# A change to a kernel

A Trainium2 kernel in raw Bass. Each change is traced through the code before it is run; then its result is given, and at the end why.

## The inputs

From the reference program:

~~~python
kernel_name = 'mk_dlrm_tower_d1_rec_r8_9a555a'
~~~

The reference program's inputs, by name, type and shape:

~~~text
r_dense_x: float32 [512, 128]
ids: int32 [512, 26]
tbl_0: float32 [125000, 128]
tbl_1: float32 [1000, 128]
tbl_2: float32 [12500, 128]
tbl_3: float32 [12500, 128]
tbl_4: float32 [1250, 128]
tbl_5: float32 [1000, 128]
tbl_6: float32 [1250, 128]
tbl_7: float32 [12500, 128]
tbl_8: float32 [1000, 128]
tbl_9: float32 [1000, 128]
tbl_10: float32 [1000, 128]
tbl_11: float32 [1250, 128]
tbl_12: float32 [1000, 128]
tbl_13: float32 [1000, 128]
tbl_14: float32 [1000, 128]
tbl_15: float32 [12500, 128]
tbl_16: float32 [1000, 128]
tbl_17: float32 [12500, 128]
tbl_18: float32 [1250, 128]
tbl_19: float32 [1000, 128]
tbl_20: float32 [1250, 128]
tbl_21: float32 [12500, 128]
tbl_22: float32 [12500, 128]
tbl_23: float32 [1250, 128]
tbl_24: float32 [1250, 128]
tbl_25: float32 [1000, 128]
W_top1: float32 [479, 512]
b_top1: float32 [512]
W_top2: float32 [512, 256]
b_top2: float32 [256]
W_top3: float32 [256, 1]
~~~

## The kernel

This version passes the check below.

~~~python
from contextlib import ExitStack
import concourse.bass as bass
from concourse import mybir
P = 128
B = 512
D = 128
NTAB = 26
F = NTAB + 1
DENSE = NTAB
PAIRS = F * (F - 1) // 2
N1, N2 = 512, 256
TILES = B // P
S = 32
SLOTS = P // S
BANK = 512
HALF = S // 2
C1, C2 = N1 // P, N2 // P
LOOKUP = [1, 5, 8, 9, 10, 12, 13, 14, 16, 19, 25]
NL = len(LOOKUP)
FULL = 9
LATER_T = 1
VOC = 1000
VC = 8
VK = VOC // VC
VM = VK // 16 * 16
VD = 3
ACHUNKS = [2] * NL
ABEFORE = [sum(ACHUNKS[:_k]) for _k in range(NL + 1)]
AWAY = 2
RAW = 3
WARM = 12
ROWB = 3
RUN = 4
GATHER = [f for f in range(NTAB) if f not in LOOKUP] + LOOKUP[FULL:]
NGA = len(GATHER)
ORDER = GATHER + LOOKUP[:FULL] + [DENSE]
SLOT_OF = {f: n for n, f in enumerate(ORDER)}
GROUPS = [[4, 4, 4, 3, 2], [4, 4, 4, 3], [4, 4, 4, 3], [4, 4, 4, 2, 1]]
GROUP_AT = [(_t, _g, sum(GROUPS[_t][:_g]), _m) for _t in range(TILES) for _g, _m in enumerate(GROUPS[_t])]
FIRST = [sum(len(_g) for _g in GROUPS[:_t]) for _t in range(TILES + 1)]
GROUPS_AFTER = {1: [0], 2: [1], 3: [2], 4: [3, 4], 6: [5], 7: [6], 8: [7]}
def first_tile(k):
    return 0 if k < FULL else LATER_T
FI = F - 1
GSIZE = [3, 3, 3, 3, 3, 3, 4, 4]
GFROM = [sum(GSIZE[:_g]) for _g in range(len(GSIZE))]
GPITCH = [_a + _m for _a, _m in zip(GFROM, GSIZE)]
GAT = [sum(_m * _p for _m, _p in zip(GSIZE[:_g], GPITCH)) for _g in range(len(GSIZE) + 1)]
ZC = 3
ZK = GAT[-1] // ZC
assert ZK * ZC == GAT[-1] and ZK <= P and sum(GSIZE) == FI
AHALF = 5
JHALF = GFROM[AHALF]
def pair_rows():
    row = {(a, b): a * (2 * F - a - 1) // 2 + b - a - 1 for a in range(F) for b in range(a + 1, F)}
    out = [None] * (ZC * P)
    for g, size in enumerate(GSIZE):
        for m in range(size):
            j = GFROM[g] + m + 1
            for i in range(j):
                c, n = divmod(GAT[g] + m * GPITCH[g] + i, ZK)
                out[c * P + n] = row[tuple(sorted((ORDER[i], ORDER[j])))]
    return out
def build(nc, denseT_in, ids, ids_lookup, tables, W1, W2, b1, b2w3_in, y):
    fp32 = mybir.dt.float32
    fp32r = mybir.dt.float32r
    u32 = mybir.dt.uint32
    i32 = mybir.dt.int32
    i16 = mybir.dt.int16
    ALU = mybir.AluOpType
    ACT = mybir.ActivationFunctionType
    with ExitStack() as ctx:
        def sb(name, shape, dt=fp32):
            return ctx.enter_context(nc.sbuf_tensor(name, shape, dt))
        def ps(name, shape):
            return ctx.enter_context(nc.psum_tensor(name, shape, fp32))
        def sem(name):
            return ctx.enter_context(nc.semaphore(name))
        ids_sb = sb("ids_sb", [P, TILES, NTAB], i32)
        ids_bc = sb("ids_bc", [P, NL, B], i16)
        rows = sb("rows", [P, ROWB, NGA, D])
        ident = sb("ident", [P, P])
        ident_r = sb("ident_r", [P, P], fp32r)
        vnr_i = sb("vnr_i", [P, VC], i32)
        vnr = sb("vnr", [P, VC])
        table_raw = sb("table_raw", [VK, RAW, VC, D])
        table_hi = sb("table_hi", [VK, 2, VC, D], fp32r)
        table_lo = sb("table_lo", [VK, 2, VC, D], fp32r)
        onehot = sb("onehot", [VK, 2, VC, B], fp32r)
        away = sb("away", [VK, 2, AWAY, B])
        featT = sb("featT", [P, TILES, P // RUN, F, RUN])
        denseT = sb("denseT", [P, TILES, P])
        gramT = sb("gramT", [P, FI, S])
        z = sb("z", [P, 2, GAT[-1]])
        zT = sb("zT", [P, ZC, 2, P])
        w1 = sb("w1", [P, ZC + 1, N1])
        w2 = sb("w2", [P, C1, N2])
        b1c = sb("b1c", [P, C1])
        b2w3 = sb("b2w3", [P, 2, N2])
        h1T = sb("h1T", [P, 2, C1, P])
        h2b = sb("h2b", [P, N2])
        h2w = sb("h2w", [P, N2])
        y_sb = sb("y_sb", [P, TILES])
        ps_tp = [ps(f"ps_tp{i}", [P, 4, P]) for i in range(2)]
        ps_gram = ps("ps_gram", [P, 2, BANK])
        ps_z = ps("ps_z", [P, BANK // P, P])
        ps_h1 = [ps(f"ps_h1{i}", [P, TILES, P]) for i in range(2)]
        ps_h2_bank = ps("ps_h2", [P, BANK])
        vnr_ps = ps_h1[1][0:VK, 0, 0:VC]
        last_z = [ps_tp[0][:, 0, :], ps_z[:, 1, :], ps_gram[:, 0, 0:P]]
        ps_h2 = [ps_h2_bank[:, 0:N2]] * (TILES - 1) + [ps_tp[1][:, 0:2, :].rearrange("p a b -> p (a b)")]
        later_bank = [ps_h2_bank, ps_z[:, :, :].rearrange("d c p -> d (c p)")]
        table_bank = [ps_gram[:, k % 2, :] for k in range(FULL)] + later_bank
        ids_in = sem("ids_in")
        bc_in = [sem(f"bc_in_{i}") for i in range(3)]
        dense_in = sem("dense_in")
        dense_used = sem("dense_used")
        w1_in = sem("w1_in")
        w2_in = sem("w2_in")
        small_in = sem("small_in")
        raw_in = [sem(f"raw_in_{i}") for i in range(RAW)]
        ident_zero = sem("ident_zero")
        ident_ready = sem("ident_ready")
        ident_r_ready = sem("ident_r_ready")
        vnr_ready = sem("vnr_ready")
        vnr_copied = sem("vnr_copied")
        rows_in = [[sem(f"rows_in_{t}_{g}") for g in range(len(GROUPS[t]))] for t in range(TILES)]
        hi_done = sem("hi_done")
        lo_done = sem("lo_done")
        onehot_dve = sem("onehot_dve")
        away_done = sem("away_done")
        warm_done = sem("warm_done")
        onehot_act = sem("onehot_act")
        table_done = sem("table_done")
        table_used = sem("table_used")
        group_done = sem("group_done")
        group_used = sem("group_used")
        gram_done = sem("gram_done")
        gramT_done = sem("gramT_done")
        z_done = sem("z_done")
        z_act = sem("z_act")
        ztp_done = sem("ztp_done")
        zT_done = sem("zT_done")
        ztp_last = sem("ztp_last")
        zT_act = sem("zT_act")
        zT_dve = sem("zT_dve")
        h1_done = sem("h1_done")
        h1_relu = sem("h1_relu")
        h2_done = sem("h2_done")
        h2_biased = sem("h2_biased")
        y_ready = sem("y_ready")
        y_out = sem("y_out")
        def square(g):
            return gramT[:, GFROM[g]:GFROM[g] + GSIZE[g], 0:GPITCH[g]]
        def packed(t, g):
            return z[:, t % 2, GAT[g]:GAT[g + 1]].rearrange("p (j i) -> p j i", i=GPITCH[g])
        def bc_ready(k):
            return bc_in[min(k, 2)], 16
        block = ctx.enter_context(nc.Block())
        @block.sync
        def _(sp):
            def load_table(k):
                src = tables[LOOKUP[k]].rearrange("(k c) d -> k c d", c=VC)
                if k >= RAW:
                    sp.wait_ge(hi_done, k - RAW + 1)
                    sp.wait_ge(lo_done, k - RAW + 1)
                sp.dma_start(table_raw[0:VM, k % RAW], src[0:VM]).then_inc(raw_in[k % RAW], 16)
                sp.dma_start(table_raw[VM:VK, k % RAW], src[VM:VK]).then_inc(raw_in[k % RAW], 16)
            def spread_ids(a, b, sem):
                sp.dma_start(ids_bc[:, a:b, :].rearrange("p k b -> p (k b)"),
                             ids_lookup[:, a * B:b * B].broadcast_to([P, (b - a) * B])).then_inc(sem, 16)
            def load_w1(c):
                sp.dma_start(w1[:, c, :], W1[:, c, :]).then_inc(w1_in, 16)
            def load_w2(c):
                sp.dma_start(w2[:, 2 * c:2 * c + 2, :], W2[:, 2 * c:2 * c + 2, :]).then_inc(w2_in, 16)
            sp.dma_start(ids_sb[:, :, :], ids.rearrange("(p t) f -> p t f", t=TILES)).then_inc(ids_in, 16)
            spread_ids(0, 1, bc_in[0])
            load_table(0)
            spread_ids(1, 2, bc_in[1])
            load_table(1)
            spread_ids(2, NL, bc_in[2])
            load_table(2)
            sp.dma_start(denseT[:, :, :], denseT_in.rearrange("d (t p) -> d t p", p=P)).then_inc(dense_in, 16)
            for c in range(ZC + 1):
                load_table(RAW + c)
                load_w1(c)
            for c in range(C1 // 2):
                load_table(RAW + ZC + 1 + c)
                load_w2(c)
            sp.dma_start(b1c[:, :], b1).then_inc(small_in, 16)
            sp.dma_start(b2w3[:, :, :].rearrange("p a n -> p (a n)"), b2w3_in.broadcast_to([P, 2 * N2])).then_inc(small_in, 16)
            for k in range(RAW + ZC + 1 + C1 // 2, NL):
                load_table(k)
            sp.wait_ge(y_ready, TILES)
            with nc.allow_non_contiguous_dma(reason="four results of a sample row are 16 bytes"):
                sp.dma_start(y.rearrange("(p t) o -> p (t o)", t=TILES), y_sb[:, :]).then_inc(y_out, 16)
            sp.wait_ge(y_out, 16)
        @block.gpsimd
        def _(pool):
            nc.gpsimd.memset(ident[:, :], 0.0).then_inc(ident_zero, 1)
            nc.gpsimd.iota(vnr_i[:, :], pattern=[[1, VC]], base=0, channel_multiplier=VC).then_inc(vnr_ready, 1)
            pool.wait_ge(ident_zero, 1)
            nc.gpsimd.affine_select(out=ident[:, :], in_=ident[:, :], compare_op=ALU.not_equal, fill=1.0,
                                    base=0, pattern=[[-1, P]], channel_multiplier=1).then_inc(ident_ready, 1)
            pool.wait_ge(ids_in, 16)
            for t in range(TILES):
                if t >= ROWB:
                    pool.wait_ge(group_done, FIRST[t - ROWB + 1])
                for g, count in enumerate(GROUPS[t]):
                    at = sum(GROUPS[t][:g])
                    for n in range(at, at + count):
                        f = GATHER[n]
                        nc.gpsimd.indirect_dma_start(
                            out=rows[:, t % ROWB, n, :], out_offset=None, in_=tables[f],
                            in_offset=bass.IndirectOffsetOnAxis(ap=ids_sb[:, t, f:f + 1].bitcast(u32), axis=0),
                        ).then_inc(rows_in[t][g], 16)
        @block.tensor
        def _(pe):
            h2_thirds = ps_h2_bank[:, :].rearrange("p (c n) -> p c n", n=P)
            def keep_busy(count, bank=ps_z):
                for _ in range(count):
                    nc.tensor.matmul(bank[:, 0:ZC, :], ident_r[:, :],
                                     ident_r[:, :].rearrange("k (o p) -> k o p", o=1).broadcast_to([P, ZC, P]),
                                     start=True, stop=True)
            def lookup(k):
                if 2 <= k < FULL:
                    pe.wait_ge(table_used, k - 1)
                elif k == FULL + 1:
                    pe.wait_ge(zT_done, 1)
                at = first_tile(k) * P
                pe.wait_ge(hi_done, k + 1)
                for n in range(2 * VC):
                    part, c = (n // VC, n % VC) if k == 0 else (n % 2, n // 2)
                    if c in (0, VD) and part == 0:
                        pe.wait_ge(onehot_dve, 2 * k + c // VD + 1)
                    if c >= VC - ACHUNKS[k] and part == 0:
                        pe.wait_ge(onehot_act, ABEFORE[k + 1] - VC + c + 1)
                    if n == (VC if k == 0 else 1):
                        pe.wait_ge(lo_done, k + 1)
                    last = nc.tensor.matmul(table_bank[k][:, at:B], (table_hi, table_lo)[part][:, k % 2, c, :],
                                            onehot[:, k % 2, c, at:B], start=n == 0, stop=n == 2 * VC - 1)
                last.then_inc(table_done, 1)
            def transpose_group(n):
                t, g, at, m = GROUP_AT[n]
                if n >= 2:
                    pe.wait_ge(group_used, n - 1)
                pe.wait_ge(rows_in[t][g], 16 * m)
                for k in range(m):
                    last = nc.tensor.transpose(ps_tp[n % 2][:, k, :], rows[:, t % ROWB, at + k, :], ident[:, :])
                last.then_inc(group_done, 1)
            def gram(t, bank):
                if bank == 0:
                    pe.wait_ge(group_used, FIRST[t + 1])
                    pe.wait_ge(table_used, FULL if t < LATER_T else NL)
                    pe.wait_ge(dense_used, 1)
                    if t >= 1:
                        pe.wait_ge(gramT_done, t)
                for k in range(HALF):
                    for s in range(SLOTS):
                        p = s * S + bank * HALF + k
                        last = nc.tensor.matmul(ps_gram[s * S:s * S + FI, bank, k * FI:(k + 1) * FI], featT[:, t, p // RUN, 0:FI, p % RUN],
                                                featT[:, t, p // RUN, 1:F, p % RUN], start=True, stop=True, tile_position=(0, s * S))
                last.then_inc(gram_done, 1)
            def transpose_z(t):
                pe.wait_ge(z_done, t + 1)
                if t == 1:
                    pe.wait_ge(table_used, NL)
                if t >= 1:
                    pe.wait_ge(zT_done, t)
                for c in range(ZC):
                    last = nc.tensor.transpose(ps_z[0:ZK, c, :], z[:, t % 2, c * ZK:(c + 1) * ZK], ident[:, :])
                last.then_inc(ztp_done, 1)
            def transpose_last_z(c):
                t = TILES - 1
                if c == 0:
                    pe.wait_ge(z_act, AHALF)
                else:
                    pe.wait_ge(z_done, t + c)
                if c == 1:
                    pe.wait_ge(zT_done, t)
                nc.tensor.transpose(last_z[c][0:ZK], z[:, t % 2, c * ZK:(c + 1) * ZK], ident[:, :]).then_inc(ztp_last, 1)
            def layer1_dense(t, half):
                if t == 0:
                    pe.wait_ge(w1_in, 16 * (ZC + 1))
                    if half == 1:
                        pe.wait_ge(table_done, NL)
                else:
                    pe.wait_ge(h1_relu, C1 * (t - 1) + C1 // 2 * (half + 1))
                for n in range(C1 // 2):
                    m = slice((half * C1 // 2 + n) * P, (half * C1 // 2 + n + 1) * P)
                    nc.tensor.matmul(ps_h1[half][:, n, :], w1[:, ZC, m], denseT[:, t, :], start=n == 0, stop=False)
            def layer1_pairs(t, half, c):
                for n in range(C1 // 2):
                    m = slice((half * C1 // 2 + n) * P, (half * C1 // 2 + n + 1) * P)
                    last = nc.tensor.matmul(ps_h1[half][:, n, :], w1[0:ZK, c, m], zT[0:ZK, c, t % 2, :],
                                            start=False, stop=n == C1 // 2 - 1 and c == ZC - 1)
                if c == ZC - 1:
                    last.then_inc(h1_done, 1)
            def dense(t):
                layer1_dense(t, 0)
                layer1_dense(t, 1)
            def pairs(t, half):
                pe.wait_ge(zT_done, t + 1)
                for c in range(ZC):
                    layer1_pairs(t, half, c)
            def layer2(t):
                if t == 0:
                    pe.wait_ge(w2_in, 16 * C1 // 2)
                    pe.wait_ge(table_used, FULL + 1)
                elif t < TILES - 1:
                    pe.wait_ge(y_ready, t)
                else:
                    pe.wait_ge(group_used, FIRST[TILES])
                    nc.tensor.matmul(ps_h2[t], ident[:, :], b2w3[:, 0, :], start=True, stop=False)
                for c in range(C1):
                    pe.wait_ge(h1_relu, C1 * t + c + 1)
                    last = nc.tensor.matmul(ps_h2[t], h1T[:, t % 2, c, :], w2[:, c, :],
                                            start=c == 0 and t < TILES - 1, stop=c == C1 - 1)
                last.then_inc(h2_done, 1)
            pe.wait_ge(ident_r_ready, 1)
            keep_busy(WARM)
            pe.wait_ge(ident_ready, 1)
            for k in range(FULL):
                lookup(k)
                for n in GROUPS_AFTER.get(k, []):
                    transpose_group(n)
            gram(0, 0)
            lookup(FULL)
            transpose_group(FIRST[2] - 1)
            gram(0, 1)
            layer1_dense(0, 0)
            transpose_group(FIRST[2])
            transpose_z(0)
            pairs(0, 0)
            transpose_group(FIRST[2] + 1)
            lookup(FULL + 1)
            layer1_dense(0, 1)
            pairs(0, 1)
            gram(1, 0)
            layer2(0)
            transpose_group(FIRST[2] + 2)
            dense(1)
            gram(1, 1)
            transpose_group(FIRST[2] + 3)
            transpose_z(1)
            transpose_group(FIRST[3])
            pairs(1, 0)
            pairs(1, 1)
            gram(2, 0)
            layer2(1)
            transpose_group(FIRST[3] + 1)
            gram(2, 1)
            dense(2)
            transpose_z(2)
            transpose_group(FIRST[3] + 2)
            pairs(2, 0)
            pairs(2, 1)
            transpose_group(FIRST[3] + 3)
            layer2(2)
            dense(3)
            pe.wait_ge(y_ready, TILES - 1)
            keep_busy(4, h2_thirds)
            transpose_group(FIRST[3] + 4)
            t = TILES - 1
            gram(t, 0)
            gram(t, 1)
            keep_busy(6, h2_thirds)
            for c in range(ZC):
                transpose_last_z(c)
                if c == 1:
                    pe.wait_ge(zT_act, 1)
                    layer1_pairs(t, 0, 0)
                    layer1_pairs(t, 1, 0)
            for c in range(1, ZC):
                pe.wait_ge(zT_dve, c)
                for half in range(2):
                    layer1_pairs(t, half, c)
            layer2(t)
        @block.scalar
        def _(act):
            def split_hi(k):
                act.wait_ge(raw_in[k % RAW], 32 * (k // RAW + 1))
                if k >= 2:
                    act.wait_ge(table_done, k - 1)
                nc.scalar.copy(table_hi[:, k % 2], table_raw[:, k % RAW]).then_inc(hi_done, 1)
            def write_away(k):
                act.wait_ge(*bc_ready(k))
                if k >= 2:
                    act.wait_ge(onehot_act, ABEFORE[k - 1])
                at = first_tile(k) * P
                for a in range(ACHUNKS[k]):
                    c = VC - ACHUNKS[k] + a
                    nc.scalar.activation(away[:, k % 2, a, at:B], ids_bc[0:VK, k, at:B], ACT.Abs,
                                         scale=-1.0, bias=vnr[0:VK, c:c + 1]).then_inc(away_done, 1)
            def write_onehot(k):
                if k >= 2:
                    act.wait_ge(table_done, k - 1)
                at = first_tile(k) * P
                for a in range(ACHUNKS[k]):
                    act.wait_ge(away_done, ABEFORE[k] + a + 1)
                    nc.scalar.activation(onehot[:, k % 2, VC - ACHUNKS[k] + a, at:B], away[:, k % 2, a, at:B], ACT.Relu,
                                         scale=-1.0, bias=1.0).then_inc(onehot_act, 1)
            def copy_table(k):
                t = first_tile(k)
                act.wait_ge(table_done, k + 1)
                nc.scalar.copy(featT[:, t:TILES, :, SLOT_OF[LOOKUP[k]], :].rearrange("d t p r -> d (t p) r"),
                               table_bank[k][:, t * P:B].rearrange("d (p r) -> d p r", r=RUN)).then_inc(table_used, 1)
            def copy_dense():
                act.wait_ge(dense_in, 16)
                nc.scalar.copy(featT[:, :, :, SLOT_OF[DENSE], :].rearrange("d t p r -> d (t p) r"),
                               denseT[:, :, :].rearrange("d t (p r) -> d (t p) r", r=RUN)).then_inc(dense_used, 1)
            def copy_group(n):
                t, g, at, m = GROUP_AT[n]
                act.wait_ge(group_done, n + 1)
                nc.scalar.copy(featT[:, t, :, at:at + m, :].rearrange("d p f r -> d f p r"),
                               ps_tp[n % 2][:, 0:m, :].rearrange("d f (p r) -> d f p r", r=RUN)).then_inc(group_used, 1)
            def relu1(t, half):
                if t == 0:
                    act.wait_ge(small_in, 32)
                act.wait_ge(h1_done, 2 * t + half + 1)
                for n in range(half * C1 // 2, (half + 1) * C1 // 2):
                    nc.scalar.activation(h1T[:, t % 2, n, :], ps_h1[n // 2][:, n % 2, :], ACT.Relu,
                                         bias=b1c[:, n:n + 1]).then_inc(h1_relu, 1)
            act.wait_ge(vnr_copied, 1)
            nc.scalar.activation(away[:, 0, 0, 0:VC], vnr[0:VK, :], ACT.Abs).then_inc(warm_done, 1)
            act.wait_ge(warm_done, 1)
            write_away(0)
            split_hi(0)
            write_onehot(0)
            write_away(1)
            split_hi(1)
            for k in range(1, FULL):
                write_onehot(k)
                if k == 2:
                    copy_dense()
                write_away(k + 1)
                split_hi(k + 1)
                copy_table(k - 1)
                for n in GROUPS_AFTER.get(k - 1, []):
                    copy_group(n)
            write_onehot(FULL)
            copy_table(FULL - 1)
            for n in GROUPS_AFTER[FULL - 1]:
                copy_group(n)
            write_away(FULL + 1)
            split_hi(FULL + 1)
            write_onehot(FULL + 1)
            copy_table(FULL)
            copy_group(FIRST[2] - 1)
            copy_group(FIRST[2])
            relu1(0, 0)
            copy_group(FIRST[2] + 1)
            copy_table(FULL + 1)
            relu1(0, 1)
            copy_group(FIRST[2] + 2)
            copy_group(FIRST[2] + 3)
            copy_group(FIRST[3])
            relu1(1, 0)
            relu1(1, 1)
            copy_group(FIRST[3] + 1)
            copy_group(FIRST[3] + 2)
            relu1(2, 0)
            relu1(2, 1)
            copy_group(FIRST[3] + 3)
            copy_group(FIRST[3] + 4)
            t = TILES - 1
            act.wait_ge(gramT_done, t + 1)
            act.wait_ge(ztp_done, t - 1)
            for g in range(AHALF):
                nc.scalar.copy(packed(t, g), square(g)).then_inc(z_act, 1)
            act.wait_ge(ztp_last, 1)
            act.wait_ge(h1_done, 2 * (t - 1))
            nc.scalar.copy(zT[0:ZK, 0, t % 2, :], last_z[0][0:ZK]).then_inc(zT_act, 1)
            relu1(t, 0)
            relu1(t, 1)
        @block.vector
        def _(dve):
            def split_lo(k):
                dve.wait_ge(hi_done, k + 1)
                if k >= 2:
                    dve.wait_ge(table_done, k - 1)
                nc.vector.tensor_tensor(table_lo[:, k % 2], table_raw[:, k % RAW], table_hi[:, k % 2].bitcast(fp32),
                                        ALU.subtract).then_inc(lo_done, 1)
            def write_onehot(k, c):
                dve.wait_ge(*bc_ready(k))
                if k >= 2:
                    dve.wait_ge(table_done, k - 1)
                at = first_tile(k) * P
                end = VD if c == 0 else VC - ACHUNKS[k]
                part = [VK, end - c, B - at]
                nc.vector.tensor_tensor(
                    onehot[:, k % 2, c:end, at:B],
                    ids_bc[0:VK, k, at:B].rearrange("k (o b) -> k o b", o=1).broadcast_to(part),
                    vnr_ps[:, c:end].rearrange("k (c o) -> k c o", o=1).broadcast_to(part),
                    ALU.is_equal).then_inc(onehot_dve, 1)
            def table(k):
                write_onehot(k, 0)
                split_lo(k)
                write_onehot(k, VD)
            def transpose_gram(t, low=0, high=FI):
                dve.wait_ge(gram_done, 2 * (t + 1))
                if t >= 1:
                    dve.wait_ge(z_done, t)
                nc.vector.transpose(gramT[:, low:high, :],
                                    ps_gram[:, :, 0:HALF * FI].rearrange("p b (q j) -> p j b q", j=FI)[:, low:high]
                                    ).then_inc(gramT_done, 1)
            def pack_pairs(t, groups=range(len(GSIZE))):
                dve.wait_ge(gramT_done, min(t, TILES - 1) + (2 if t == TILES - 1 else 1))
                if t >= 2:
                    dve.wait_ge(ztp_done, t - 1)
                for g in groups:
                    last = nc.vector.tensor_copy(packed(t, g), square(g))
                last.then_inc(z_done, 1)
            def copy_zT(t):
                dve.wait_ge(ztp_done, t + 1)
                if t >= 2:
                    dve.wait_ge(h1_done, 2 * (t - 1))
                nc.vector.tensor_copy(zT[0:ZK, :, t % 2, :], ps_z[0:ZK, 0:ZC, :]).then_inc(zT_done, 1)
            def copy_last_zT(c):
                t = TILES - 1
                dve.wait_ge(ztp_last, c + 1)
                dve.wait_ge(h1_done, 2 * (t - 1))
                nc.vector.tensor_copy(zT[0:ZK, c, t % 2, :], last_z[c][0:ZK]).then_inc(zT_dve, 1)
            def finish(t):
                dve.wait_ge(h2_done, t + 1)
                if t == 0:
                    dve.wait_ge(small_in, 32)
                src = ps_h2[t]
                if t < TILES - 1:
                    if t >= 1:
                        dve.wait_ge(y_ready, t)
                    nc.vector.tensor_tensor(h2b[:, :], ps_h2[t], b2w3[:, 0, :], ALU.add).then_inc(h2_biased, 1)
                    dve.wait_ge(h2_biased, t + 1)
                    src = h2b[:, :]
                nc.vector.scalar_tensor_tensor(h2w[:, :], src, 0.0, b2w3[:, 1, :], op0=ALU.max, op1=ALU.mult,
                                               accum_out=y_sb[:, t:t + 1]).then_inc(y_ready, 1)
            dve.wait_ge(vnr_ready, 1)
            nc.vector.tensor_copy(vnr[:, :], vnr_i[:, :]).then_inc(vnr_copied, 1)
            nc.vector.tensor_copy(vnr_ps, vnr_i[0:VK, :]).then_inc(vnr_copied, 1)
            dve.wait_ge(ident_ready, 1)
            nc.vector.tensor_copy(ident_r[:, :], ident[:, :]).then_inc(ident_r_ready, 1)
            dve.wait_ge(vnr_copied, 2)
            write_onehot(0, 0)
            write_onehot(0, VD)
            split_lo(0)
            for k in range(1, FULL + 1):
                table(k)
            transpose_gram(0)
            pack_pairs(0)
            copy_zT(0)
            table(FULL + 1)
            finish(0)
            transpose_gram(1)
            pack_pairs(1)
            copy_zT(1)
            finish(1)
            transpose_gram(2)
            pack_pairs(2)
            copy_zT(2)
            finish(2)
            transpose_gram(TILES - 1, 0, JHALF)
            transpose_gram(TILES - 1, JHALF, FI)
            pack_pairs(TILES - 1, range(AHALF, AHALF + 2))
            pack_pairs(TILES - 1, range(AHALF + 2, len(GSIZE)))
            copy_last_zT(1)
            copy_last_zT(2)
            finish(TILES - 1)
_INS = ["denseT", "ids", "ids_lookup"] + [f"tbl_{i}" for i in range(NTAB)] + ["W1", "W2", "b1", "b2w3"]
def kernel(**inputs):
    import numpy as _np
    import concourse.bacc as _bacc
    from concourse import mybir as _mybir
    from concourse.bass_utils import run_bass_kernel_spmd as _run
    a = {name: _np.ascontiguousarray(value) for name, value in inputs.items()}
    a["denseT"] = a["r_dense_x"].reshape(P, TILES, D).transpose(2, 1, 0).reshape(D, B)
    by_feature = a["ids"].reshape(P, TILES, NTAB).transpose(2, 1, 0)[_np.array(LOOKUP)]
    a["ids_lookup"] = _np.ascontiguousarray(by_feature).view(_np.int16).reshape(1, NL * B, 2)[:, :, 0]
    rows = pair_rows()
    w1 = _np.zeros(((ZC + 1) * P, N1), _np.float32)
    kept = _np.array([n for n, r in enumerate(rows) if r is not None])
    w1[kept] = a["W_top1"][_np.array([r for r in rows if r is not None])]
    w1[ZC * P:] = a["W_top1"][PAIRS:]
    a["W1"] = w1.reshape(ZC + 1, P, N1).transpose(1, 0, 2)
    a["W2"] = a["W_top2"].reshape(C1, P, N2).transpose(1, 0, 2)
    a["b1"] = a["b_top1"].reshape(C1, P).T
    a["b2w3"] = _np.concatenate([a["b_top2"], a["W_top3"][:, 0]]).reshape(1, 2 * N2)
    nc = _bacc.Bacc("TRN2", target_bir_lowering=False, num_devices=1)
    arrays, aps = {}, []
    for name in _INS:
        x = _np.ascontiguousarray(a[name])
        arrays[f"in_{name}"] = x
        aps.append(nc.dram_tensor(f"in_{name}", x.shape, _mybir.dt.from_np(x.dtype), kind="ExternalInput").ap())
    y = nc.dram_tensor("out_y", (B, 1), _mybir.dt.float32, kind="ExternalOutput").ap()
    build(nc, aps[0], aps[1], aps[2], aps[3:3 + NTAB], *aps[3 + NTAB:], y)
    r = _run(nc, [arrays], core_ids=[0])
    return r.results[0]["out_y"]
~~~

## The check

Each version is built for the chip and then run in the instruction-level simulator with its race detector on. The run must end, and the outputs must be finite and agree with the reference within bounds. A version can fail by a data race, a semaphore race, a deadlock, NaN or inf, wrong values, a read of memory that it has not written, or a refusal by the build. The simulator fills memory that was never written with NaN and refuses most reads of bytes that still belong to an earlier tile.

## Change 1, to the kernel above

~~~diff
--- before.py
+++ after.py
@@ -38,7 +38,7 @@
 GROUPS = [[4, 4, 4, 3, 2], [4, 4, 4, 3], [4, 4, 4, 3], [4, 4, 4, 2, 1]]
 GROUP_AT = [(_t, _g, sum(GROUPS[_t][:_g]), _m) for _t in range(TILES) for _g, _m in enumerate(GROUPS[_t])]
 FIRST = [sum(len(_g) for _g in GROUPS[:_t]) for _t in range(TILES + 1)]
-GROUPS_AFTER = {1: [0], 2: [1], 3: [2], 4: [3, 4], 6: [5], 7: [6], 8: [7]}
+GROUPS_AFTER = {2: [0], 3: [1], 4: [2], 5: [3, 4], 6: [5], 7: [6], 8: [7]}
 def first_tile(k):
     return 0 if k < FULL else LATER_T
 FI = F - 1
@@ -83,6 +83,7 @@
         ident_r = sb("ident_r", [P, P], fp32r)
         vnr_i = sb("vnr_i", [P, VC], i32)
         vnr = sb("vnr", [P, VC])
+        ids_r = sb("ids_r", [P, TILES], fp32r)
         table_raw = sb("table_raw", [VK, RAW, VC, D])
         table_hi = sb("table_hi", [VK, 2, VC, D], fp32r)
         table_lo = sb("table_lo", [VK, 2, VC, D], fp32r)
@@ -109,10 +110,12 @@
         vnr_ps = ps_h1[1][0:VK, 0, 0:VC]
         last_z = [ps_tp[0][:, 0, :], ps_z[:, 1, :], ps_gram[:, 0, 0:P]]
         ps_h2 = [ps_h2_bank[:, 0:N2]] * (TILES - 1) + [ps_tp[1][:, 0:2, :].rearrange("p a b -> p (a b)")]
-        later_bank = [ps_h2_bank, ps_z[:, :, :].rearrange("d c p -> d (c p)")]
+        later_bank = [ps_h2_bank, ps_h1[0][:, :, :].rearrange("d t p -> d (t p)")]
         table_bank = [ps_gram[:, k % 2, :] for k in range(FULL)] + later_bank
         ids_in = sem("ids_in")
-        bc_in = [sem(f"bc_in_{i}") for i in range(3)]
+        bc_in = [sem(f"bc_in_{k}") for k in range(1, NL)]
+        ids_r_ready = sem("ids_r_ready")
+        first_ids = sem("first_ids")
         dense_in = sem("dense_in")
         dense_used = sem("dense_used")
         w1_in = sem("w1_in")
@@ -154,8 +157,11 @@
             return gramT[:, GFROM[g]:GFROM[g] + GSIZE[g], 0:GPITCH[g]]
         def packed(t, g):
             return z[:, t % 2, GAT[g]:GAT[g + 1]].rearrange("p (j i) -> p j i", i=GPITCH[g])
-        def bc_ready(k):
-            return bc_in[min(k, 2)], 16
+        def ids_ready(k):
+            return (first_ids, 1) if k == 0 else (bc_in[k - 1], 16)
+        def ids_of(k):
+            at = first_tile(k) * P
+            return ps_h1[0][0:VK, :, :].rearrange("k t p -> k (t p)") if k == 0 else ids_bc[0:VK, k, at:B]
         block = ctx.enter_context(nc.Block())
         @block.sync
         def _(sp):
@@ -166,31 +172,33 @@
                     sp.wait_ge(lo_done, k - RAW + 1)
                 sp.dma_start(table_raw[0:VM, k % RAW], src[0:VM]).then_inc(raw_in[k % RAW], 16)
                 sp.dma_start(table_raw[VM:VK, k % RAW], src[VM:VK]).then_inc(raw_in[k % RAW], 16)
-            def spread_ids(a, b, sem):
-                sp.dma_start(ids_bc[:, a:b, :].rearrange("p k b -> p (k b)"),
-                             ids_lookup[:, a * B:b * B].broadcast_to([P, (b - a) * B])).then_inc(sem, 16)
+            def spread_ids(k):
+                sp.dma_start(ids_bc[:, k, :], ids_lookup[:, k * B:(k + 1) * B].broadcast_to([P, B])).then_inc(bc_in[k - 1], 16)
             def load_w1(c):
                 sp.dma_start(w1[:, c, :], W1[:, c, :]).then_inc(w1_in, 16)
             def load_w2(c):
                 sp.dma_start(w2[:, 2 * c:2 * c + 2, :], W2[:, 2 * c:2 * c + 2, :]).then_inc(w2_in, 16)
             sp.dma_start(ids_sb[:, :, :], ids.rearrange("(p t) f -> p t f", t=TILES)).then_inc(ids_in, 16)
-            spread_ids(0, 1, bc_in[0])
             load_table(0)
-            spread_ids(1, 2, bc_in[1])
+            spread_ids(1)
             load_table(1)
-            spread_ids(2, NL, bc_in[2])
+            spread_ids(2)
             load_table(2)
+            spread_ids(3)
+            load_table(3)
+            spread_ids(4)
             sp.dma_start(denseT[:, :, :], denseT_in.rearrange("d (t p) -> d t p", p=P)).then_inc(dense_in, 16)
             for c in range(ZC + 1):
-                load_table(RAW + c)
+                load_table(RAW + 1 + c)
+                spread_ids(RAW + 2 + c)
                 load_w1(c)
             for c in range(C1 // 2):
-                load_table(RAW + ZC + 1 + c)
+                load_table(RAW + ZC + 2 + c)
+                spread_ids(RAW + ZC + 3 + c)
                 load_w2(c)
             sp.dma_start(b1c[:, :], b1).then_inc(small_in, 16)
             sp.dma_start(b2w3[:, :, :].rearrange("p a n -> p (a n)"), b2w3_in.broadcast_to([P, 2 * N2])).then_inc(small_in, 16)
-            for k in range(RAW + ZC + 1 + C1 // 2, NL):
-                load_table(k)
+            load_table(NL - 1)
             sp.wait_ge(y_ready, TILES)
             with nc.allow_non_contiguous_dma(reason="four results of a sample row are 16 bytes"):
                 sp.dma_start(y.rearrange("(p t) o -> p (t o)", t=TILES), y_sb[:, :]).then_inc(y_out, 16)
@@ -222,11 +230,15 @@
                     nc.tensor.matmul(bank[:, 0:ZC, :], ident_r[:, :],
                                      ident_r[:, :].rearrange("k (o p) -> k o p", o=1).broadcast_to([P, ZC, P]),
                                      start=True, stop=True)
+            def broadcast_first_ids():
+                pe.wait_ge(ids_r_ready, 1)
+                for t in range(TILES):
+                    last = nc.tensor.matmul(ps_h1[0][:, t, :], ids_r[:, t:t + 1].broadcast_to([P, P]), ident_r[:, :],
+                                            start=True, stop=True)
+                last.then_inc(first_ids, 1)
             def lookup(k):
                 if 2 <= k < FULL:
                     pe.wait_ge(table_used, k - 1)
-                elif k == FULL + 1:
-                    pe.wait_ge(zT_done, 1)
                 at = first_tile(k) * P
                 pe.wait_ge(hi_done, k + 1)
                 for n in range(2 * VC):
@@ -263,8 +275,6 @@
                 last.then_inc(gram_done, 1)
             def transpose_z(t):
                 pe.wait_ge(z_done, t + 1)
-                if t == 1:
-                    pe.wait_ge(table_used, NL)
                 if t >= 1:
                     pe.wait_ge(zT_done, t)
                 for c in range(ZC):
@@ -282,8 +292,7 @@
             def layer1_dense(t, half):
                 if t == 0:
                     pe.wait_ge(w1_in, 16 * (ZC + 1))
-                    if half == 1:
-                        pe.wait_ge(table_done, NL)
+                    pe.wait_ge(table_used, NL)
                 else:
                     pe.wait_ge(h1_relu, C1 * (t - 1) + C1 // 2 * (half + 1))
                 for n in range(C1 // 2):
@@ -299,14 +308,14 @@
             def dense(t):
                 layer1_dense(t, 0)
                 layer1_dense(t, 1)
-            def pairs(t, half):
+            def pairs(t):
                 pe.wait_ge(zT_done, t + 1)
-                for c in range(ZC):
-                    layer1_pairs(t, half, c)
+                for half in range(2):
+                    for c in range(ZC):
+                        layer1_pairs(t, half, c)
             def layer2(t):
                 if t == 0:
                     pe.wait_ge(w2_in, 16 * C1 // 2)
-                    pe.wait_ge(table_used, FULL + 1)
                 elif t < TILES - 1:
                     pe.wait_ge(y_ready, t)
                 else:
@@ -318,7 +327,9 @@
                                             start=c == 0 and t < TILES - 1, stop=c == C1 - 1)
                 last.then_inc(h2_done, 1)
             pe.wait_ge(ident_r_ready, 1)
-            keep_busy(WARM)
+            keep_busy(WARM // 2)
+            broadcast_first_ids()
+            keep_busy(WARM // 2)
             pe.wait_ge(ident_ready, 1)
             for k in range(FULL):
                 lookup(k)
@@ -328,24 +339,20 @@
             lookup(FULL)
             transpose_group(FIRST[2] - 1)
             gram(0, 1)
-            layer1_dense(0, 0)
-            transpose_group(FIRST[2])
+            lookup(FULL + 1)
             transpose_z(0)
-            pairs(0, 0)
-            transpose_group(FIRST[2] + 1)
-            lookup(FULL + 1)
-            layer1_dense(0, 1)
-            pairs(0, 1)
+            dense(0)
+            pairs(0)
             gram(1, 0)
             layer2(0)
-            transpose_group(FIRST[2] + 2)
+            for n in range(FIRST[2], FIRST[3] - 1):
+                transpose_group(n)
+            gram(1, 1)
             dense(1)
-            gram(1, 1)
-            transpose_group(FIRST[2] + 3)
+            transpose_group(FIRST[3] - 1)
             transpose_z(1)
+            pairs(1)
             transpose_group(FIRST[3])
-            pairs(1, 0)
-            pairs(1, 1)
             gram(2, 0)
             layer2(1)
             transpose_group(FIRST[3] + 1)
@@ -353,18 +360,14 @@
             dense(2)
             transpose_z(2)
             transpose_group(FIRST[3] + 2)
-            pairs(2, 0)
-            pairs(2, 1)
-            transpose_group(FIRST[3] + 3)
-            layer2(2)
-            dense(3)
-            pe.wait_ge(y_ready, TILES - 1)
-            keep_busy(4, h2_thirds)
-            transpose_group(FIRST[3] + 4)
+            pairs(2)
+            for n in range(FIRST[3] + 3, FIRST[4]):
+                transpose_group(n)
             t = TILES - 1
             gram(t, 0)
             gram(t, 1)
-            keep_busy(6, h2_thirds)
+            layer2(t - 1)
+            dense(t)
             for c in range(ZC):
                 transpose_last_z(c)
                 if c == 1:
@@ -384,13 +387,13 @@
                     act.wait_ge(table_done, k - 1)
                 nc.scalar.copy(table_hi[:, k % 2], table_raw[:, k % RAW]).then_inc(hi_done, 1)
             def write_away(k):
-                act.wait_ge(*bc_ready(k))
+                act.wait_ge(*ids_ready(k))
                 if k >= 2:
                     act.wait_ge(onehot_act, ABEFORE[k - 1])
                 at = first_tile(k) * P
                 for a in range(ACHUNKS[k]):
                     c = VC - ACHUNKS[k] + a
-                    nc.scalar.activation(away[:, k % 2, a, at:B], ids_bc[0:VK, k, at:B], ACT.Abs,
+                    nc.scalar.activation(away[:, k % 2, a, at:B], ids_of(k), ACT.Abs,
                                          scale=-1.0, bias=vnr[0:VK, c:c + 1]).then_inc(away_done, 1)
             def write_onehot(k):
                 if k >= 2:
@@ -431,7 +434,7 @@
             split_hi(1)
             for k in range(1, FULL):
                 write_onehot(k)
-                if k == 2:
+                if k == 5:
                     copy_dense()
                 write_away(k + 1)
                 split_hi(k + 1)
@@ -445,18 +448,16 @@
             write_away(FULL + 1)
             split_hi(FULL + 1)
             write_onehot(FULL + 1)
+            copy_group(FIRST[2] - 1)
             copy_table(FULL)
-            copy_group(FIRST[2] - 1)
-            copy_group(FIRST[2])
+            copy_table(FULL + 1)
             relu1(0, 0)
-            copy_group(FIRST[2] + 1)
-            copy_table(FULL + 1)
             relu1(0, 1)
-            copy_group(FIRST[2] + 2)
-            copy_group(FIRST[2] + 3)
-            copy_group(FIRST[3])
+            for n in range(FIRST[2], FIRST[3]):
+                copy_group(n)
             relu1(1, 0)
             relu1(1, 1)
+            copy_group(FIRST[3])
             copy_group(FIRST[3] + 1)
             copy_group(FIRST[3] + 2)
             relu1(2, 0)
@@ -482,16 +483,17 @@
                 nc.vector.tensor_tensor(table_lo[:, k % 2], table_raw[:, k % RAW], table_hi[:, k % 2].bitcast(fp32),
                                         ALU.subtract).then_inc(lo_done, 1)
             def write_onehot(k, c):
-                dve.wait_ge(*bc_ready(k))
+                dve.wait_ge(*ids_ready(k))
                 if k >= 2:
                     dve.wait_ge(table_done, k - 1)
                 at = first_tile(k) * P
                 end = VD if c == 0 else VC - ACHUNKS[k]
                 part = [VK, end - c, B - at]
+                row = vnr[0:VK, c:end] if k == 0 else vnr_ps[:, c:end]
                 nc.vector.tensor_tensor(
                     onehot[:, k % 2, c:end, at:B],
-                    ids_bc[0:VK, k, at:B].rearrange("k (o b) -> k o b", o=1).broadcast_to(part),
-                    vnr_ps[:, c:end].rearrange("k (c o) -> k c o", o=1).broadcast_to(part),
+                    ids_of(k).rearrange("k (o b) -> k o b", o=1).broadcast_to(part),
+                    row.rearrange("k (c o) -> k c o", o=1).broadcast_to(part),
                     ALU.is_equal).then_inc(onehot_dve, 1)
             def table(k):
                 write_onehot(k, 0)
@@ -539,16 +541,17 @@
             nc.vector.tensor_copy(vnr_ps, vnr_i[0:VK, :]).then_inc(vnr_copied, 1)
             dve.wait_ge(ident_ready, 1)
             nc.vector.tensor_copy(ident_r[:, :], ident[:, :]).then_inc(ident_r_ready, 1)
+            dve.wait_ge(ids_in, 16)
+            nc.vector.tensor_copy(ids_r[:, :], ids_sb[:, :, LOOKUP[0]]).then_inc(ids_r_ready, 1)
             dve.wait_ge(vnr_copied, 2)
             write_onehot(0, 0)
             write_onehot(0, VD)
             split_lo(0)
-            for k in range(1, FULL + 1):
+            for k in range(1, NL):
                 table(k)
             transpose_gram(0)
             pack_pairs(0)
             copy_zT(0)
-            table(FULL + 1)
             finish(0)
             transpose_gram(1)
             pack_pairs(1)
~~~

### Trace

1. Hunks in order.
- GROUPS_AFTER moves groups 0..4 one lookup later.
- New `ids_r` [P, 4] fp32r.
- `later_bank[1]` moves from ps_z to ps_h1[0].
- `bc_in` becomes ten semaphores; `ids_r_ready` and `first_ids` are new.
- `ids_of(0)` reads ps_h1[0]; other k read ids_bc.
- SP sends ids one feature at a time, interleaved with the tables.
- PE gains `broadcast_first_ids`. Waits on zT_done (lookup 10), table_used (transpose_z(1), layer2(0)) and table_done (layer1_dense) go; `table_used, NL` is added in layer1_dense(0).
- `pairs` takes both halves, the PE order changes, and the late keep_busy calls go with `y_ready, TILES - 1`.
- ACT: copy_dense at k == 5, copies reordered.
- DVE: the k = 0 row comes from `vnr`, ids_r is written, and table(10) moves before transpose_gram(0).

2. Do all ids arrive? SP issues 1, 2, 3, 4. The first loop gives RAW+2+c = 5..8 with tables 4..7; the second gives 9 and 10 with tables 8 and 9; then table 10. Ten features use `bc_in[k - 1]`, 16 each, one DMA per semaphore. Ids 10 follow load_table(9), which needs hi_done 7 and lo_done 7; split_lo(6) needs hi_done 7 and table_done 5. DenseT follows load_table(3), which needs hi_done 1 and lo_done 1, so ACT's copy_dense at k = 5 can be met. No cycle here.

3. Is the first row of ids right? `ids_r[:, t:t+1].broadcast_to([P, P])` against ident_r gives out[m, n] = ids[n, t]. Ids use "(p t) f", so column (t, p) is sample 4p+t, the same order as ids_lookup on the host. The ids are at most 999, and comparison is with exact integers 8p+c. The four matmuls each start; clearing has_written clears no data, so columns written before stay. `last.then_inc(first_ids, 1)` covers all four, since matmuls complete in order. ids_r is written after `dve.wait_ge(ids_in, 16)`; PE waits for ids_r_ready. Values hold, given that fp32r carries ten significant bits.

4. Are the operands legal? At k = 0 VectorE would have two PSUM inputs if vnr_ps stayed; `row = vnr[0:VK, c:end] if k == 0` leaves one PSUM input. vnr is complete after `vnr_copied, 2`. The output is SBUF. ACT reads [125, 512] fp32 of PSUM in one bank. ids_r adds 16 bytes per partition. ids_bc index 0 is never written, but `ids_of(0)` never reads it.

5. Who uses ps_h1[0] at the start? ACT: `act.wait_ge(*ids_ready(0))` is first_ids ≥ 1, then two Abs activations read `ids_of(k)`, partitions 0..124 of the whole bank. DVE: `dve.wait_ge(*ids_ready(0))` is also first_ids ≥ 1, then `write_onehot(0, 0)` and `write_onehot(0, VD)` read the same 125 partitions and columns. Does anything order the two engines? The ACT instructions increment away_done, which only ACT waits for. The DVE instructions increment onehot_dve, which PE waits for. ACT's next cross wait is raw_in; DVE waits for hi_done only in split_lo(0), after its two reads. So both streams can start from the same increment and overlap. The Trainium skill's PSUM page says that two different engines on one bank × quadrant at once raise PSUM_COLLISION, and names ScalarE read with VectorE read among the pairs measured. The bytes are only read, so an ordinary data race on values is absent; the fault is the bank conflict.

6. Did other banks already have such pairs? vnr_ps is read by DVE alone. ACT reads last_z[0] in ps_tp[0] while DVE reads ps_z and ps_gram. copy_table uses ps_gram for tables 0..8, and the DVE's transpose waits for gram_done, after table_used; for tables 9 and 10 the earlier code used ps_h2 and ps_z, ordered by its waits on table_used (layer2(0), transpose_z(1)) and zT_done (lookup 10). The earlier code therefore had no unordered ACT and DVE reads of one bank, and gives no proof that they are tolerated.

7. Later use of ps_h1[0]: lookup(10) writes columns 128..511. It follows onehot_dve 21 and onehot_act counts far past k = 0, so the first readers have finished. copy_table(10) raises table_used to 11; layer1_dense(0, 0) waits for `table_used, NL`. That also covers ps_h1[1]: table_done 11 lies behind the last vnr_ps read. The start at n = 0 clears the bank's bits, so n = 1 overwrites. Old lookup data is not added in.

8. Removed waits. layer2(0) writes the ps_h2 bank, read by copy_table(9): dense(0) on PE already waited for table_used 11. transpose_z(1) needs no table wait, since ps_z holds no table now. The late y_ready 3 guarded keep_busy on ps_h2; layer2(3) writes ps_tp[1] after group_used 18.

9. Order by hand. Group 8 needs group_used 7. ACT copies it, then tables 9 and 10, then relu1(0). PE: lookup(10), transpose_z(0), dense(0), pairs(0), gram(1, 0) with group_used 9. Groups 9, 10, 11 need used 8, 9, 10; ACT copies 9 right after relu1(0, 1). Group 12 needs 11, group 13 needs 12. ACT's relu1(1) follows copy 12, and PE's pairs(1) needs zT_done 2, so both move. Groups 16 and 17 need 15 and 16: copies 13, 14, 15 precede relu1(2). gram(3, 0) needs 18, met after copies 16 and 17.

10. DVE finish(2) needs h2_done 3, from layer2(2) after gram(3, 1), and transpose_gram(3) follows it. dense(3) needs h1_relu 10 and 12, from relu1(2), before the last groups on ACT. z_act needs gramT_done 4, after finish(2). No deadlock. h1T slot 0 is rewritten after h1_done 5, issued behind layer2(0); slot 1 after h1_done 7, behind layer2(1). zT slot 0 waits for h1_done 2, slot 1 for 4.

11. Weighing: counts, values and buffer reuse close. What stays open is step 5: ScalarE and VectorE, both released by first_ids, reading one PSUM bank with no order between them. The data would be right if only writes counted as conflicts, so a pass remains quite possible. As the Trainium skill counts reads against reads as a collision, the forecast is a PSUM bank conflict, met at the start.

Verdict before the run: it fails with a data race (chance of passing: 45 in 100).

### Result

The version failed with a data race.

~~~text
PsumBankConflict: PSUM bank conflict (core 0): Activation READ(ps_h10) and the earlier DVE READ(ps_h10) both use PSUM bank 5, partitions 0-31, and nothing orders them: the earlier instruction is DVE instruction #6 and engine Activation is only synchronized with DVE instructions through #4.
Prior Instruction I-1580 : DVE TensorTensor wait:S[first_ids]>=1 out=[dt.float32r@onehot_set+1536:[[8192, 125], [1, 1536]]] in=[dt.float32@ps_h10_set:[[512, 125], [0, 3], [1, 512]], dt.float32@vnr_set+3:[[8, 125], [1, 3], [0, 512]]] op=AluOpType.is_equal  update:S[onehot_dve]++1
Current Instruction I-1346 : ACT Activation wait:S[first_ids]>=1 out=[dt.float32@away_set:[[2048, 125], [1, 512]]] in=[dt.float32@ps_h10_set:[[512, 125], [1, 512]], dt.float32@vnr_set+6:[[8, 125], [1, 1]], -1, 0] func=ActivationFunctionType.Abs  update:S[away_done]++1
~~~

## Trying a fix

Step 5 already found this fault. The ACT instruction I-1346 is the first Abs of `write_away(0)`; the DVE instruction I-1580 is `write_onehot(0, VD)`. Both wait only for `first_ids` at 1 and read `ps_h10`, bank 5. A repair has to order the two engines.

~~~diff
--- before.py
+++ after.py
@@ -389,4 +389,6 @@
             def write_away(k):
                 act.wait_ge(*ids_ready(k))
+                if k == 0:
+                    act.wait_ge(onehot_dve, 2)
                 if k >= 2:
                     act.wait_ge(onehot_act, ABEFORE[k - 1])
~~~

`onehot_dve` reaches 2 only after both VectorE reads of `ps_h1[0]` for table 0, so both Abs reads follow them. Those VectorE instructions precede `split_lo(0)` and need nothing from ACT after `write_away(0)`, so no cycle arises. Later increments of `onehot_dve` follow the two counted ones. The later banks and counts appear ordered too; the remaining risk is a second fault that this early stop hid in the reordered code. Chance of passing: 83 in 100.

The patched version passed the check.

The run confirms that the wait on `onehot_dve` orders the two readers and that no second fault shows in the simulator; the patched version was not run on a chip. The patch cures the fault and keeps the change. It gives up the overlap of ACT's two Abs reads, and of `split_hi(0)` behind them, with DVE's two k = 0 reads. "A repair has to order the two engines" is too strong: separate banks would also do.

## Why change 1 failed

The Trainium skill's PSUM page gives the deciding rule: two engines on one bank and quadrant at once conflict, read against read included. It measured ScalarE and VectorE reads raising `PSUM_COLLISION` and returning wrong data, so an overlap harms a chip as well; this kernel was not run on one. Before the change both engines took the k = 0 ids from `ids_bc` in SBUF, where the bank rule does not apply, and only DVE read `vnr_ps`.

The trace in hindsight. The forecast was right, and steps 5 and 6 decided it: the readers share partitions 0..124 of one bank with no order between them, and the earlier code offered no such pair as a precedent.

The doubt in step 11, whether a conflict needs a write, is settled: the checker refuses two unordered reads. Step 3's proviso on fp32r and the order argued in steps 9 and 10 are supported by the patched version, which keeps the `ids_r` matmuls and that schedule and passed.

To carry over. When a change moves an operand from SBUF into PSUM, list every engine that reads or writes that bank and find a semaphore path between each two engines whose accesses share a quadrant of it; a VectorE read and a ScalarE read of one bank and quadrant, released by one increment with nothing else ordering them, already conflict.
